# A change to a kernel

A Trainium2 kernel in Tile for eight cores. Each change is traced through the code before it is run; then its result is given, and at the end why.

## The inputs

From the reference program:

~~~python
kernel_name = 'mk_flamingo_gated_d1_seqx_r4_252ca5'
~~~

The reference program's inputs, by name, type and shape, before any split over the cores:

~~~text
x: bfloat16 [16, 100, 512]
ctx_2048: bfloat16 [16, 361, 512]
g_xattn: bfloat16 [1]
g_ffn: bfloat16 [1]
L0_xattn_Wq: bfloat16 [512, 512]
L0_xattn_Wk: bfloat16 [512, 512]
L0_xattn_Wv: bfloat16 [512, 512]
L0_ffn_router_w: bfloat16 [8, 512]
L0_ffn_w_gate_up: bfloat16 [8, 512, 2048]
L0_ffn_w_down: bfloat16 [8, 1024, 512]
L0_ffn_shared_gate_up: bfloat16 [512, 2048]
L0_ffn_shared_down: bfloat16 [1024, 512]
~~~

## The kernel

This version passes the check below.

~~~python
from concourse import bass, mybir
from concourse.masks import make_identity
BF = mybir.dt.bfloat16
F32 = mybir.dt.float32
I32 = mybir.dt.int32
AF = mybir.ActivationFunctionType
OP = mybir.AluOpType
AX = mybir.AxisListType.X
RG = [list(range(8))]
CORES = ("core_a", "core_b", "hbm")
NB = 2
N = 100
M = 361
D = 512
H = 32
E = 8
CAP = 48
S = E * CAP
MT = [(0, 121), (121, 120), (241, 120)]
ACT_EXP_LN_SET = "natural_log_exp_and_others"
SAFE_NORM2 = 240.0
def input_shard_spec():
    return {"x": (CORES, None, None), "ctx_2048": (CORES, None, None)}
def kernel(tc, ins, outs):
    nc = tc.nc
    out = outs[0]
    pid = nc.partition_id()
    with (
        tc.sbuf_pool(name="cst", bufs=1) as cst,
        tc.sbuf_pool(name="wk", bufs=2) as wk,
        tc.sbuf_pool(name="fb", bufs=1) as fb,
        tc.psum_pool(name="ps", bufs=1) as ps,
    ):
        _kernel(tc, nc, ins, out, pid, cst, wk, fb, ps)
def _kernel(tc, nc, ins, out, pid, cst, wk, fb, ps):
    V, A, G, T = nc.vector, nc.scalar, nc.gpsimd, nc.tensor
    ET = mybir.EngineType
    Wk, Wv = ins["L0_xattn_Wk"], ins["L0_xattn_Wv"]
    wk_n = cst.tile([128, 4, D], BF, name="wk_n")
    wv_n = cst.tile([128, 4, D], BF, name="wv_n")
    wq_n = cst.tile([128, 4, D], BF, name="wq_n")
    x_n = cst.tile([N, NB, D], BF, name="x_n")
    c_n = cst.tile([128, 6, D], BF, name="c_n", tag="early")
    r_n = cst.tile([E, D], BF, name="r_n")
    gx = cst.tile([128, 2], BF, name="gx")
    ctx = ins["ctx_2048"].rearrange("b m d -> (b m) d")
    def halves(w, s):
        return w.rearrange("(c p s) i -> s p c i", p=128, s=2)[s]
    nc.sync.dma_start(out=x_n[:], in_=ins["x"].rearrange("b n d -> n b d"))
    nc.sync.dma_start(out=wq_n[:], in_=ins["L0_xattn_Wq"].rearrange("(c p) i -> p c i", p=128))
    nc.sync.dma_start(out=wk_n[:, 0:2], in_=halves(Wk, 0))
    nc.sync.dma_start(out=wk_n[:, 2:4], in_=halves(Wv, 0))
    nc.sync.dma_start(out=c_n[:, 0:3], in_=ctx[0:384].rearrange("(t p) d -> p t d", p=128))
    nc.sync.dma_start(out=wv_n[:, 0:2], in_=halves(Wk, 1))
    nc.sync.dma_start(out=wv_n[:, 2:4], in_=halves(Wv, 1))
    nc.sync.dma_start(out=c_n[:, 3:5], in_=ctx[384:640].rearrange("(t p) d -> p t d", p=128))
    nc.sync.dma_start(out=c_n[:82, 5], in_=ctx[640:722])
    nc.sync.dma_start(out=r_n[:], in_=ins["L0_ffn_router_w"][:, :])
    nc.sync.dma_start(out=gx[:, 0:1], in_=ins["g_xattn"][:].unsqueeze(0).to_broadcast([128, 1]))
    nc.sync.dma_start(out=gx[:, 1:2], in_=ins["g_ffn"][:].unsqueeze(0).to_broadcast([128, 1]))
    sgu = cst.tile([128, 4, 2048], BF, name="sgu")
    sdn = cst.tile([128, 8, D], BF, name="sdn")
    egu = cst.tile([128, 4, 2048], BF, name="egu")
    edn = cst.tile([128, 8, D], BF, name="edn")
    nc.sync.dma_start(out=sgu[:], in_=ins["L0_ffn_shared_gate_up"].rearrange("(a p) f -> p a f", p=128))
    nc.sync.dma_start(out=sdn[:], in_=ins["L0_ffn_shared_down"].rearrange("(a p) f -> p a f", p=128))
    nc.sync.dma_start(out=egu[:], in_=ins["L0_ffn_w_gate_up"][bass.ds(pid, 1)].rearrange("o (a p) f -> p (o a) f", p=128))
    nc.sync.dma_start(out=edn[:], in_=ins["L0_ffn_w_down"][bass.ds(pid, 1)].rearrange("o (a p) f -> p (o a) f", p=128))
    with tc.manual_schedule(engines={ET.PE, ET.Activation, ET.DVE}):
        _compute(tc, nc, ins, out, cst, wk, fb, ps, V, A, G, T, wk_n, wv_n, wq_n, x_n, c_n, r_n, gx, sgu, sdn, egu, edn)
def _compute(tc, nc, ins, out, cst, wk, fb, ps, V, A, G, T, wk_n, wv_n, wq_n, x_n, c_n, r_n, gx, sgu, sdn, egu, edn):
    A.preload_act_table_set(ACT_EXP_LN_SET)
    def mtile(shape, dt):
        return ps.tile(shape, dt, name="m", tag="m", bufs=3)
    def stile(shape, dt):
        return ps.tile(shape, dt, name="s", tag="s", bufs=2)
    ones = cst.tile([128, D], BF, name="ones")
    V.memset(ones[:], 1.0)
    ident = cst.tile([128, 128], BF, name="ident")
    make_identity(nc, ident[:])
    eps6 = cst.tile([128, 1], F32, name="eps6")
    eps5 = cst.tile([128, 1], F32, name="eps5")
    V.memset(eps6[:], 1e-6)
    V.memset(eps5[:], 1e-5)
    pidx = cst.tile([128, 1], I32, name="pidx")
    G.iota(pidx[:], pattern=[[0, 1]], base=0, channel_multiplier=1)
    blk = cst.tile([128, 8, 16], BF, name="blk")
    ones8 = ones[:, :128].rearrange("p (a b) -> p a b", a=8)
    G.affine_select(blk[:], ones8, pattern=[[-16, 8], [0, 16]], compare_op=OP.is_ge, fill=0.0, base=0, channel_multiplier=1)
    G.affine_select(blk[:], blk[:], pattern=[[16, 8], [0, 16]], compare_op=OP.is_ge, fill=0.0, base=15, channel_multiplier=-1)
    va = cst.tile([128, 6, H, 17], BF, name="va")
    G.memset(va[:, :, :, 16:17], 1.0)
    pball = cst.tile([128, 14, 832], BF, name="pball")
    G.memset(pball[:, :, 800:832], 0.0)
    nk = cst.tile([128, NB, M], BF, name="nk")
    nq = cst.tile([128, NB * N], BF, name="nq")
    tri = cst.tile([N, N], BF, name="tri")
    G.affine_select(tri[:], ones[:N, :N], pattern=[[1, N]], compare_op=OP.is_gt, fill=0.0, base=0, channel_multiplier=-1)
    iota_c = cst.tile([N, CAP], BF, name="iota_c")
    G.iota(iota_c[:], pattern=[[1, CAP]], base=1, channel_multiplier=0, allow_small_or_imprecise_dtypes=True)
    wdesc = cst.tile([N, E], F32, name="wdesc")
    G.iota(wdesc[:], pattern=[[-1, E]], base=E, channel_multiplier=0, allow_small_or_imprecise_dtypes=True)
    warm = mtile([128, D], F32)
    for _ in range(7):
        T.matmul(warm[:], ones[:, :128], ones[:], start=True, stop=True)
    wkT = cst.tile([128, 4, D], BF, name="wkT")
    wvT = cst.tile([128, 4, D], BF, name="wvT")
    wqT = cst.tile([128, 4, D], BF, name="wqT")
    rwT = cst.tile([128, 4, E], BF, name="rwT")
    cT = cst.tile([128, 4, NB * M], BF, name="cT")
    xT = cst.tile([128, 4, NB, N], BF, name="xT")
    qbd = cst.tile([128, 4, 2, NB, N], BF, name="qbd")
    kT = cst.tile([128, 4, NB * M], BF, name="kT")
    def transpose_w(dst, src):
        p = stile([128, 4, D], BF)
        for k in range(4):
            for c in range(4):
                T.transpose(p[:, k, c * 128:(c + 1) * 128], src[:, c, k * 128:(k + 1) * 128], ident[:])
        V.tensor_copy(dst[:, 0:2], p[:, 0:2])
        A.copy(dst[:, 2:4], p[:, 2:4])
    def transpose_c(t0, engs):
        p = stile([128, 3, 4, 128], BF)
        for i in range(3):
            t = t0 + i
            sz = 128 if t < 5 else 82
            for k in range(4):
                T.transpose(p[:, i, k, :sz], c_n[:sz, t, k * 128:(k + 1) * 128], ident[:sz, :sz])
            o = cT[:, :, t * 128:t * 128 + sz]
            if engs[i] is A:
                A.copy(o, p[:, i, :, :sz])
            else:
                V.tensor_copy(o, p[:, i, :, :sz])
    def ln_apply(src, dst, st):
        mv = wk.tile([N, 2], F32, name="ln_mv")
        rs = wk.tile([N, 1], F32, name="ln_rs")
        V.bn_aggr(mv[:], st)
        A.activation(rs[:], mv[:, 1:2], AF.Ln, bias=eps5[:N])
        A.activation(rs[:], rs[:], AF.Exp, scale=-0.5)
        return mv, rs
    def k_proj(w, b, mt):
        m0, sz = MT[mt]
        c0 = b * M + m0
        p = mtile([128, D], F32)
        for k in range(4):
            T.matmul(p[:sz], cT[:, k, c0:c0 + sz], w[:, k, :], start=k == 0, stop=k == 3)
        return p
    def otile1(shape, dt):
        return ps.tile(shape, dt, name="o", tag="o", bufs=1)
    def squares(raw, shape):
        t = wk.tile(shape, BF, name="sq", bufs=4)
        A.activation(t[:], raw, AF.Square)
        return t
    def head_sum(p, sq):
        T.matmul(p, blk[:].rearrange("p h i -> p (h i)"), sq, start=True, stop=True)
    def rms(p, shape):
        ln = wk.tile(shape, F32, name="lnr")
        r = wk.tile(shape, F32, name="rr", bufs=4)
        A.activation(ln[:], p, AF.Ln, bias=eps6[:], scale=1.0 / 16)
        A.activation(r[:], ln[:], AF.Exp, scale=-0.5)
        return r
    def note_sq(acc, ap, cols, first):
        if first:
            G.tensor_mul(acc, ap, ap)
            return
        t = wk.tile([128, M], BF, name="nsq")
        G.tensor_mul(t[:, :cols], ap, ap)
        G.tensor_add(acc, acc, t[:, :cols])
    class KP:
        def __init__(self, b, cp):
            self.b, self.cs = b, (2 * cp, 2 * cp + 1)
        def proj(self, wide=False):
            if wide:
                s = stile([128, 2, 512], F32)
                self.raw = [s[:, 0, :M], s[:, 1, :M]]
            else:
                self.raw = [mtile([128, M], F32)[:] for _ in range(2)]
            self.sq = []
            for raw, c in zip(self.raw, self.cs):
                for k in range(4):
                    T.matmul(raw, wkT[:, k, c * 128:(c + 1) * 128], cT[:, k, self.b * M:self.b * M + M], start=k == 0, stop=k == 3)
                self.sq.append(squares(raw, [128, M]))
        def ss(self):
            self.r = []
            for i, t in enumerate((otile1, mtile)):
                p = t([128, M], F32)
                head_sum(p[:], self.sq[i][:])
                self.r.append(rms(p[:], [128, M]))
        def mul(self):
            for raw, c, r in zip(self.raw, self.cs, self.r):
                dst = kT[:, c, self.b * M:self.b * M + M]
                V.tensor_tensor(dst, raw, r[:], op=OP.mult)
                note_sq(nk[:, self.b], dst, M, c == 0)
    def v_evac(p, b, mt, eng):
        sz = MT[mt][1]
        o, i = va[:sz, 3 * b + mt, :, 0:16], p[:sz].rearrange("p (h d) -> p h d", d=16)
        if eng is A:
            A.copy(o, i)
        else:
            V.tensor_copy(o, i)
    def do_flag():
        mx = wk.tile([128, 3], F32, name="bmx")
        for i, (t, cols) in enumerate(((nk[:, 0], M), (nk[:, 1], M), (nq[:], NB * N))):
            p = mtile([128, M], F32)
            head_sum(p[:, :cols], t)
            V.reduce_max(mx[:, i:i + 1], p[:, :cols], axis=AX)
        indb = wk.tile([128, 3], BF, name="indb")
        V.tensor_scalar(indb[:], mx[:], SAFE_NORM2, None, op0=OP.is_gt)
        return flag_load(indb[:], 128, 3, "safe")
    def flag_load(ind, rows, cols, name):
        p = mtile([128, D], F32)
        T.matmul(p[:1, :cols], ones[:rows, 0:1], ind, start=True, stop=True)
        fl = wk.tile([1, 1], F32, name="fl")
        fli = cst.tile([1, 1], I32, name=f"fli_{name}")
        V.reduce_sum(fl[:], p[:1, :cols], axis=AX)
        V.tensor_copy(fli[:], fl[:])
        return nc.values_load(fli[:], min_val=0, max_val=512)
    x1 = cst.tile([N, NB, D], F32, name="x1")
    st2 = cst.tile([N, NB, 2, 6], F32, name="st2")
    xn2 = cst.tile([N, NB, D], BF, name="xn2")
    xn2T = cst.tile([128, NB, 4, N], BF, name="xn2T")
    tg = cst.tile([128, 2], F32, name="tg")
    units = [(b, cp, gp, mt) for b in range(NB) for cp in range(2) for gp in range(2) for mt in range(3)]
    pb = {}
    otile = {}
    def scores(u):
        b, cp, gp, mt = units[u]
        m0, sz = MT[mt]
        c0 = b * M + m0
        s = stile([128, 2, 512], F32)
        for c2 in range(2):
            for g2 in range(2):
                g = 2 * gp + g2
                c = 2 * cp + c2
                r = slice(32 * g, 32 * g + 32)
                T.matmul(s[:sz, g2, c2 * 200:c2 * 200 + 200], kT[r, c, c0:c0 + sz],
                         qbd[r, c, :, b, :], start=True, stop=True)
        pb[u] = pball[:, u % 14, :]
        A.activation(pb[u][:sz, 0:800].rearrange("p (a f) -> p a f", a=2), s[:sz, :, 0:400], AF.Exp, scale=0.25)
    def av(grp):
        b, cp, gp, _ = units[3 * grp]
        if gp == 0:
            otile[b, cp] = ps.tile([128, 16, 17], F32, name="o", tag="o", bufs=1)
        o = otile[b, cp]
        for c2 in range(2):
            for g2 in range(2):
                for j in range(2):
                    hl = 8 * c2 + 2 * (2 * gp + g2) + j
                    i0 = g2 * 400 + c2 * 200 + j * 100
                    for mt in range(3):
                        sz = MT[mt][1]
                        T.matmul(o[:, hl, :], pb[3 * grp + mt][:sz, i0:i0 + 128], va[:sz, 3 * b + mt, 16 * cp + hl, :],
                                 start=mt == 0, stop=mt == 2)
    def o_evac(b, cp):
        o = otile[b, cp]
        cs = slice(cp * 256, cp * 256 + 256)
        rc = wk.tile([N, 16], F32, name="rc")
        at = wk.tile([N, 256], F32, name="at")
        V.reciprocal(rc[:], o[:N, :, 16])
        V.tensor_mul(at[:].rearrange("p (h d) -> p h d", d=16), o[:N, :, 0:16], rc[:].unsqueeze(2).to_broadcast([N, 16, 16]))
        V.scalar_tensor_tensor(x1[:, b, cs], at[:], tg[:N, 0:1], x_n[:, b, cs], op0=OP.mult, op1=OP.add)
        V.bn_stats(st2[:, b, cp], x1[:, b, cs])
    def attention_exact(b):
        for h in range(H):
            c, g, j = h // 8, (h % 8) // 2, h % 2
            r = slice(32 * g, 32 * g + 32)
            hs = slice(16 * h, 16 * h + 16)
            p = mtile([128, D], F32)
            T.matmul(p[:N, :M], qbd[r, c, j, b, :], kT[r, c, b * M:b * M + M], start=True, stop=True)
            mx = fb.tile([N, 1], F32, name="fmx")
            V.reduce_max(mx[:], p[:N, :M], axis=AX)
            V.tensor_scalar(mx[:], mx[:], -0.25, None, op0=OP.mult)
            pe = fb.tile([N, M], BF, name="fpe")
            sm = fb.tile([N, 1], F32, name="fsm")
            A.activation(pe[:], p[:N, :M], AF.Exp, scale=0.25, bias=mx[:], accum_out=sm[:])
            V.reciprocal(sm[:], sm[:])
            V.tensor_mul(sm[:], sm[:], tg[:N, 0:1])
            pt = mtile([128, 3, 128], BF)
            pts = fb.tile([128, 3, 128], BF, name="fpts")
            for mt in range(3):
                m0, sz = MT[mt]
                T.transpose(pt[:sz, mt, :N], pe[:, m0:m0 + sz], ident[:N, :N])
                V.tensor_copy(pts[:sz, mt, :N], pt[:sz, mt, :N])
            o = mtile([128, D], F32)
            for mt in range(3):
                m0, sz = MT[mt]
                T.matmul(o[:N, :16], pts[:sz, mt, :N], va[:sz, 3 * b + mt, h, 0:16], start=mt == 0, stop=mt == 2)
            V.scalar_tensor_tensor(x1[:, b, hs], o[:N, :16], sm[:], x_n[:, b, hs], op0=OP.mult, op1=OP.add)
        for cp in range(2):
            V.bn_stats(st2[:, b, cp], x1[:, b, cp * 256:cp * 256 + 256])
    mask = cst.tile([N, NB, E], BF, name="mask")
    cm = cst.tile([N, NB, E], BF, name="cm")
    sel = cst.tile([N, NB, E, CAP], BF, name="sel")
    selT = cst.tile([128, 3, NB, N], BF, name="selT")
    xs = cst.tile([N, NB, D], BF, name="xs")
    R = {}
    def router_ln(b):
        R[b, "ln"] = ln_apply(x1[:, b], xn2[:, b], st2[:, b])
    def router_xn(b):
        mv, rs = R[b, "ln"]
        V.tensor_scalar(xn2[:, b], x1[:, b], mv[:, 0:1], rs[:], op0=OP.subtract, op1=OP.mult)
        p = mtile([128, 4, 128], BF)
        for k in range(4):
            T.transpose(p[:, k, :N], xn2[:, b, k * 128:(k + 1) * 128], ident[:N, :N])
        V.tensor_copy(xn2T[:, b], p[:, :, :N])
    def router_logits(b):
        p = mtile([128, D], F32)
        for k in range(4):
            T.matmul(p[:N, :E], xn2T[:, b, k, :], rwT[:, k, :], start=k == 0, stop=k == 3)
        mx = wk.tile([N, 1], F32, name="mx")
        V.reduce_max(mx[:], p[:N, :E], axis=AX)
        gate = wk.tile([N, 1], F32, name="gate")
        A.activation(gate[:], mx[:], AF.Exp, scale=-1.0)
        w = wk.tile([N, E], F32, name="w")
        V.scalar_tensor_tensor(w[:], p[:N, :E], mx[:], wdesc[:], op0=OP.is_equal, op1=OP.mult)
        wm = wk.tile([N, 1], F32, name="wm")
        V.reduce_max(wm[:], w[:], axis=AX)
        V.tensor_scalar(mask[:, b], w[:], wm[:], None, op0=OP.is_equal)
        R[b, "gate"] = gate
    def router_pos(b):
        gate = R[b, "gate"]
        pp = mtile([128, D], F32)
        if b:
            T.matmul(pp[:N, :E], ones[:N, :N], mask[:, 0], start=True, stop=False)
        T.matmul(pp[:N, :E], tri[:], mask[:, b], start=b == 0, stop=True)
        V.tensor_scalar(gate[:], gate[:], 1.0, None, op0=OP.add)
        V.reciprocal(gate[:], gate[:])
        V.tensor_scalar(xs[:, b], xn2[:, b], gate[:], None, op0=OP.mult)
        V.scalar_tensor_tensor(cm[:, b], pp[:N, :E], 1.0, mask[:, b], op0=OP.add, op1=OP.mult)
        V.tensor_tensor(sel[:, b], iota_c[:].unsqueeze(1).to_broadcast([N, E, CAP]),
                        cm[:, b].unsqueeze(2).to_broadcast([N, E, CAP]), op=OP.is_equal)
    def router_selT(b):
        pt = mtile([128, 4, 128], BF)
        for s in range(3):
            T.transpose(pt[:, s, :N], sel[:, b].rearrange("p e c -> p (e c)")[:, s * 128:(s + 1) * 128], ident[:N, :N])
        V.tensor_copy(selT[:, :, b, :], pt[:, 0:3, :N])
    gu0 = cst.tile([128, 8, 2, N], BF, name="gu0")
    hs = cst.tile([128, 8, NB, N], BF, name="hs")
    def shared0(j):
        p = mtile([128, 2, N], F32)
        for u in range(2):
            f0 = u * 1024 + j * 128
            for k in range(4):
                T.matmul(p[:, u], sgu[:, k, f0:f0 + 128], xn2T[:, 0, k, :], start=k == 0, stop=k == 3)
        V.tensor_copy(gu0[:, j], p[:])
    st1 = wk.tile([N, NB, 6], F32, name="st1")
    mv1 = wk.tile([N, NB, 2], F32, name="mv1")
    rs1 = wk.tile([N, NB], F32, name="rs1")
    xn = cst.tile([N, NB, D], BF, name="xn")
    for b in range(NB):
        V.bn_stats(st1[:, b], x_n[:, b])
    for b in range(NB):
        V.bn_aggr(mv1[:, b], st1[:, b])
    A.activation(rs1[:], mv1[:, :, 1], AF.Ln, bias=eps5[:N])
    A.activation(rs1[:], rs1[:], AF.Exp, scale=-0.5)
    transpose_w(wqT, wq_n)
    for b in range(NB):
        V.tensor_scalar(xn[:, b], x_n[:, b], mv1[:, b, 0:1], rs1[:, b:b + 1], op0=OP.subtract, op1=OP.mult)
    p = mtile([128, 4, 2, 128], BF)
    for b in range(NB):
        for k in range(4):
            T.transpose(p[:, k, b, :N], xn[:, b, k * 128:(k + 1) * 128], ident[:N, :N])
    V.tensor_copy(xT[:], p[:, :, :, :N])
    transpose_w(wkT, wk_n)
    qs = stile([128, 2, 512], F32)
    for c in range(4):
        for k in range(4):
            T.matmul(qs[:, c // 2, (c % 2) * 200:(c % 2) * 200 + 200], wqT[:, k, c * 128:(c + 1) * 128],
                     xT[:, k].rearrange("p b n -> p (b n)"), start=k == 0, stop=k == 3)
    qsq = [squares(qs[:, i, :400], [128, 400]) for i in range(2)]
    def c_tr(t, eng):
        sz = 128 if t < 5 else 82
        p = mtile([128, 4, 128], BF)
        for k in range(4):
            T.transpose(p[:, k, :sz], c_n[:sz, t, k * 128:(k + 1) * 128], ident[:sz, :sz])
        o = cT[:, :, t * 128:t * 128 + sz]
        if eng is A:
            A.copy(o, p[:, :, :sz])
        else:
            V.tensor_copy(o, p[:, :, :sz])
    c_tr(0, V)
    c_tr(1, A)
    c_tr(2, V)
    qr = []
    for i in range(2):
        p = mtile([128, 400], F32)
        head_sum(p[:], qsq[i][:])
        qr.append(rms(p[:], [128, 400]))
    kp = {(b, cp): KP(b, cp) for b in range(NB) for cp in range(2)}
    kp[0, 0].proj(wide=True)
    par_i = cst.tile([128, 1], I32, name="par_i")
    V.tensor_scalar(par_i[:], pidx[:], 4, 1, op0=OP.logical_shift_right, op1=OP.bitwise_and)
    par = cst.tile([128, 2], F32, name="par")
    V.tensor_copy(par[:, 1:2], par_i[:])
    V.tensor_scalar(par[:, 0:1], par[:, 1:2], -1.0, 1.0, op0=OP.mult, op1=OP.add)
    for i in range(2):
        for j in range(2):
            V.scalar_tensor_tensor(qbd[:, 2 * i:2 * i + 2, j].rearrange("p c b n -> p c (b n)"),
                                   qs[:, i, :400].rearrange("p (c f) -> p c f", c=2), par[:, j:j + 1],
                                   qr[i][:].rearrange("p (c f) -> p c f", c=2), op0=OP.mult, op1=OP.mult)
    kp[0, 0].ss()
    kp[0, 1].proj()
    kp[0, 0].mul()
    scores(0)
    kp[0, 1].ss()
    scores(1)
    kp[0, 1].mul()
    for c in range(4):
        for j in range(2):
            note_sq(nq[:], qbd[:, c, j].rearrange("p b n -> p (b n)"), NB * N, c + j == 0)
    scores(2)
    def wv_tr(i):
        p = mtile([128, 2, D], BF)
        for k2 in range(2):
            for c in range(4):
                T.transpose(p[:, k2, c * 128:(c + 1) * 128], wv_n[:, c, (2 * i + k2) * 128:(2 * i + k2 + 1) * 128], ident[:])
        V.tensor_copy(wvT[:, 2 * i:2 * i + 2], p[:])
    st = {}
    def vp(b, mt):
        st["v", b, mt] = k_proj(wvT, b, mt)
    def ve(b, mt):
        v_evac(st["v", b, mt], b, mt, V)
    def tanh_g():
        A.activation(tg[:], gx[:], AF.Exp, scale=2.0)
        V.tensor_scalar(tg[:], tg[:], 1.0, None, op0=OP.add)
        V.reciprocal(tg[:], tg[:])
        V.tensor_scalar(tg[:], tg[:], -2.0, 1.0, op0=OP.mult, op1=OP.add)
    def rw():
        pr = mtile([128, 4, 128], BF)
        for k in range(4):
            T.transpose(pr[:, k, :E], r_n[:, k * 128:(k + 1) * 128], ident[:E, :E])
        V.tensor_copy(rwT[:], pr[:, :, :E])
    flags = {}
    def flag():
        flags["safe"] = do_flag()
    fill = {
        2: [lambda: wv_tr(0), lambda: wv_tr(1)],
        3: [lambda: c_tr(3, V), lambda: c_tr(4, V)],
        4: [lambda: c_tr(5, V), kp[1, 0].proj],
        5: [lambda: vp(0, 0), kp[1, 0].ss],
        6: [lambda: ve(0, 0), kp[1, 0].mul],
        7: [kp[1, 1].proj, lambda: vp(0, 1)],
        8: [kp[1, 1].ss, lambda: ve(0, 1), tanh_g],
        9: [kp[1, 1].mul, lambda: vp(0, 2), lambda: ve(0, 2)],
        10: [lambda: av(0)],
        11: [lambda: av(1), lambda: o_evac(0, 0), lambda: vp(1, 0)],
        12: [lambda: ve(1, 0), lambda: av(2)],
        13: [lambda: av(3), lambda: o_evac(0, 1)],
        14: [lambda: vp(1, 1), lambda: ve(1, 1), lambda: router_ln(0)],
        15: [lambda: vp(1, 2), lambda: ve(1, 2), rw],
        16: [lambda: router_xn(0), lambda: av(4)],
        17: [lambda: router_logits(0)],
        18: [lambda: av(5), lambda: o_evac(1, 0)],
        19: [lambda: router_pos(0), lambda: shared0(0)],
        20: [lambda: router_selT(0), lambda: shared0(1)],
        21: [lambda: av(6), flag],
        22: [lambda: shared0(2)],
        23: [lambda: shared0(3)],
    }
    for f in fill[2]:
        f()
    for u in range(3, 24):
        scores(u)
        for f in fill[u]:
            f()
    av(7)
    shared0(4)
    o_evac(1, 1)
    with tc.If(flags["safe"] > 0):
        for b in range(NB):
            attention_exact(b)
        router_ln(0)
        router_xn(0)
        router_logits(0)
        router_pos(0)
        router_selT(0)
        for j in range(5):
            shared0(j)
    router_ln(1)
    shared0(5)
    router_xn(1)
    shared0(6)
    router_logits(1)
    shared0(7)
    def shared1(j):
        p = ps.tile([128, 2, N], F32, name="o", tag="o", bufs=1) if j % 2 else mtile([128, 2, N], F32)
        for u in range(2):
            f0 = u * 1024 + j * 128
            for k in range(4):
                T.matmul(p[:, u], sgu[:, k, f0:f0 + 128], xn2T[:, 1, k, :], start=k == 0, stop=k == 3)
        sl = wk.tile([128, S], F32, name="sl")
        A.activation(sl[:, :N], p[:, 0], AF.Silu)
        V.tensor_mul(hs[:, j, 1], sl[:, :N], p[:, 1])
    def shared_silu0():
        for q in range(2):
            js = slice(4 * q, 4 * q + 4)
            sl = wk.tile([128, 4, N], BF, name="sl0")
            A.activation(sl[:], gu0[:, js, 0], AF.Silu)
            G.tensor_mul(hs[:, js, 0], sl[:], gu0[:, js, 1])
    shared1(0)
    router_pos(1)
    shared1(1)
    snd = cst.tile([128, E, 4, CAP], BF, name="snd")
    rcv = cst.tile([128, E, 4, CAP], BF, name="rcv")
    for kk in range(2):
        p = stile([128, 2, 512], F32)
        for k2 in range(2):
            k = 2 * kk + k2
            for b in range(NB):
                T.matmul(p[:, k2, :S], xs[:, b, k * 128:(k + 1) * 128], sel[:, b].rearrange("p e c -> p (e c)"), start=b == 0, stop=b == 1)
            o, i = snd[:, :, k, :], p[:, k2, :S].rearrange("p (e c) -> p e c", c=CAP)
            if k2:
                A.copy(o, i)
            else:
                V.tensor_copy(o, i)
    with tc.collective(replica_groups=RG, shared_outs=[rcv[:]], sems=1) as cc:
        (rs,) = cc.sems
        inc = cc.remote_dma_broadcast_einops(rcv[:].rearrange("p r k c -> p r (k c)"), snd[:].rearrange("p r k c -> p r (k c)"),
                                             remote_sem=rs, rearrange="R p S c -> S p R c")
        cc.wait_inc(rs, inc, acquire=[rcv[:]])
    shared_silu0()
    for j in range(2, 8):
        shared1(j)
    router_selT(1)
    for b in range(NB):
        y = mtile([N, D], F32)
        for j in range(8):
            T.matmul(y[:], hs[:, j, b], sdn[:, j, :], start=j == 0, stop=j == 7)
        V.scalar_tensor_tensor(x1[:, b], y[:], tg[:N, 1:2], x1[:, b], op0=OP.mult, op1=OP.add)
    he = cst.tile([128, 8, S], BF, name="he", tag="early")
    for j in range(8):
        s = stile([128, 2, 512], F32)
        for u in range(2):
            f0 = u * 1024 + j * 128
            for k in range(4):
                T.matmul(s[:, u, :S], egu[:, k, f0:f0 + 128], rcv[:, :, k, :], start=k == 0, stop=k == 3)
        sl = wk.tile([128, S], F32, name="sl")
        A.activation(sl[:], s[:, 0, :S], AF.Silu)
        V.tensor_mul(he[:, j, :], sl[:], s[:, 1, :S])
    ret = []
    def down(c):
        p = mtile([128, S], F32)
        for j in range(8):
            T.matmul(p[:], edn[:, j, c * 128:(c + 1) * 128], he[:, j, :], start=j == 0, stop=j == 7)
        so = cst.tile([128, E, CAP], BF, name=f"so{c}")
        ro = cst.tile([128, E, CAP], BF, name=f"ro{c}")
        A.copy(so[:].rearrange("p e c -> p (e c)"), p[:])
        with tc.collective(replica_groups=RG, shared_outs=[ro[:]], sems=1) as cc:
            (rs,) = cc.sems
            inc = cc.remote_dma_broadcast_einops(ro[:], so[:], remote_sem=rs, rearrange="R p S c -> S p R c")
            cc.wait_inc(rs, inc, acquire=[ro[:]])
        ret.append(ro)
    ytile = {}
    def combine(c):
        hf = c // 2
        if c % 2 == 0:
            ytile[hf] = stile([N, NB, 256], F32)
        y = ytile[hf]
        pt = mtile([128, 3, 128], BF)
        flat = ret[c][:].rearrange("p e c -> p (e c)")
        for s in range(3):
            T.transpose(pt[:, s, :], flat[:, s * 128:(s + 1) * 128], ident[:])
        os = wk.tile([128, 3, 128], BF, name="os")
        V.tensor_copy(os[:], pt[:])
        for b in range(NB):
            for s in range(3):
                T.matmul(y[:, b, (c % 2) * 128:(c % 2) * 128 + 128], selT[:, s, b, :], os[:, s, :], start=s == 0, stop=s == 2)
    def final(hf):
        f0 = hf * 256
        fin = cst.tile([N, NB, 256], BF, name=f"fin{hf}")
        allf = cst.tile([N, 8, NB, 256], BF, name=f"allf{hf}")
        V.scalar_tensor_tensor(fin[:], ytile[hf][:], tg[:N, 1:2], x1[:, :, f0:f0 + 256], op0=OP.mult, op1=OP.add)
        with tc.collective(replica_groups=RG, shared_outs=[allf[:]], sems=1) as cc:
            (rs,) = cc.sems
            inc = cc.remote_dma_broadcast_einops(allf[:].rearrange("p r b d -> p r (b d)"), fin[:].rearrange("p b d -> p (b d)"),
                                                 remote_sem=rs, repeat="R p f -> S p R f")
            cc.wait_inc(rs, inc, acquire=[allf[:]])
        nc.sync.dma_start(out=out.rearrange("b n d -> n b d")[:, :, f0:f0 + 256], in_=allf[:].rearrange("p r b d -> p (r b) d"))
    down(0)
    down(1)
    down(2)
    down(3)
    combine(0)
    combine(1)
    final(0)
    combine(2)
    combine(3)
    final(1)
~~~

## The check

Each version is built for the chip and then run in the instruction-level simulator with its race detector on. The run must end, and the outputs must be finite and agree with the reference within bounds. A version can fail by a data race, a semaphore race, a deadlock, NaN or inf, wrong values, a read of memory that it has not written, or a refusal by the build. The simulator fills memory that was never written with NaN and refuses most reads of bytes that still belong to an earlier tile. Tile gives a tile its slot at its first write; tiles of one tag take their slots in the order in which the code first writes them, while other ready work may be reordered; a deadlock over slots is found when the kernel is built. The race detector takes semaphore waits and drains, with what follows from them, as order. Queue order serves between TensorE's matmuls and transposes, except in the row-tile case below; on another engine it does not order a compute instruction's write after an earlier compute instruction's read, whatever the distance. It also counts as data races, when nothing orders them, two engines on one PSUM bank and 32-partition quadrant, reads included; two matmuls from different row tiles of one tiling mode into one bank and quadrant; and two Pool instructions in which different Q7 cores both read or both write the same 16 partitions, the cores being counted from each operand's start partition. A wait on an engine's compute instruction covers its earlier compute instructions. Most reads of SBUF or PSUM bytes last written under another tensor's name are refused, padding included.

## Change 1, to the kernel above

~~~diff
--- before.py
+++ after.py
@@ -36,9 +36,9 @@
     V, A, G, T = nc.vector, nc.scalar, nc.gpsimd, nc.tensor
     ET = mybir.EngineType
     Wk, Wv = ins["L0_xattn_Wk"], ins["L0_xattn_Wv"]
-    wk_n = cst.tile([128, 4, D], BF, name="wk_n")
+    wk_n = cst.tile([128, 4, D], BF, name="wk_n", tag="wkn")
     wv_n = cst.tile([128, 4, D], BF, name="wv_n")
-    wq_n = cst.tile([128, 4, D], BF, name="wq_n")
+    wq_n = cst.tile([128, 4, D], BF, name="wq_n", tag="wqn")
     x_n = cst.tile([N, NB, D], BF, name="x_n")
     c_n = cst.tile([128, 6, D], BF, name="c_n", tag="early")
     r_n = cst.tile([E, D], BF, name="r_n")
@@ -58,7 +58,7 @@
     nc.sync.dma_start(out=r_n[:], in_=ins["L0_ffn_router_w"][:, :])
     nc.sync.dma_start(out=gx[:, 0:1], in_=ins["g_xattn"][:].unsqueeze(0).to_broadcast([128, 1]))
     nc.sync.dma_start(out=gx[:, 1:2], in_=ins["g_ffn"][:].unsqueeze(0).to_broadcast([128, 1]))
-    sgu = cst.tile([128, 4, 2048], BF, name="sgu")
+    sgu = cst.tile([128, 4, 2048], BF, name="sgu", tag="sgu")
     sdn = cst.tile([128, 8, D], BF, name="sdn")
     egu = cst.tile([128, 4, 2048], BF, name="egu")
     edn = cst.tile([128, 8, D], BF, name="edn")
@@ -88,9 +88,17 @@
     ones8 = ones[:, :128].rearrange("p (a b) -> p a b", a=8)
     G.affine_select(blk[:], ones8, pattern=[[-16, 8], [0, 16]], compare_op=OP.is_ge, fill=0.0, base=0, channel_multiplier=1)
     G.affine_select(blk[:], blk[:], pattern=[[16, 8], [0, 16]], compare_op=OP.is_ge, fill=0.0, base=15, channel_multiplier=-1)
-    va = cst.tile([128, 6, H, 17], BF, name="va")
-    G.memset(va[:, :, :, 16:17], 1.0)
-    pball = cst.tile([128, 14, 832], BF, name="pball")
+    ones4 = ones[:].rearrange("p (a b) -> p a b", a=4)
+    ssel = cst.tile([128, 4, 32], BF, name="ssel")
+    G.affine_select(ssel[:], ones4[:, :, :32], pattern=[[128, 4], [-16, 32]], compare_op=OP.is_ge, fill=0.0, base=0, channel_multiplier=1)
+    G.affine_select(ssel[:], ssel[:], pattern=[[-128, 4], [16, 32]], compare_op=OP.is_ge, fill=0.0, base=15, channel_multiplier=-1)
+    bsel = cst.tile([32, 4, 128], BF, name="bsel")
+    G.affine_select(bsel[:], ones4[:32], pattern=[[128, 4], [1, 128]], compare_op=OP.is_ge, fill=0.0, base=0, channel_multiplier=-16)
+    G.affine_select(bsel[:], bsel[:], pattern=[[-128, 4], [-1, 128]], compare_op=OP.is_ge, fill=0.0, base=15, channel_multiplier=16)
+    va = cst.tile([128, 3, NB, H, 17], BF, name="va")
+    for mt in range(3):
+        G.memset(va[:, mt, :, :, 16:17], 1.0)
+    pball = cst.tile([128, 13, 832], BF, name="pball")
     G.memset(pball[:, :, 800:832], 0.0)
     nk = cst.tile([128, NB, M], BF, name="nk")
     nq = cst.tile([128, NB * N], BF, name="nq")
@@ -109,27 +117,21 @@
     rwT = cst.tile([128, 4, E], BF, name="rwT")
     cT = cst.tile([128, 4, NB * M], BF, name="cT")
     xT = cst.tile([128, 4, NB, N], BF, name="xT")
-    qbd = cst.tile([128, 4, 2, NB, N], BF, name="qbd")
-    kT = cst.tile([128, 4, NB * M], BF, name="kT")
-    def transpose_w(dst, src):
-        p = stile([128, 4, D], BF)
-        for k in range(4):
+    qbd = cst.tile([128, NB, 4, 2, N], BF, name="qbd")
+    kT = cst.tile([128, NB, 4, M], BF, name="kT")
+    def keep_warm(n):
+        for _ in range(n):
+            w = mtile([128, D], F32)
+            T.matmul(w[:], ones[:, :128], ones[:], start=True, stop=True)
+    def transpose_half(dst, src, h, tile, eng):
+        p = tile([128, 2, D], BF)
+        for k in range(2):
             for c in range(4):
-                T.transpose(p[:, k, c * 128:(c + 1) * 128], src[:, c, k * 128:(k + 1) * 128], ident[:])
-        V.tensor_copy(dst[:, 0:2], p[:, 0:2])
-        A.copy(dst[:, 2:4], p[:, 2:4])
-    def transpose_c(t0, engs):
-        p = stile([128, 3, 4, 128], BF)
-        for i in range(3):
-            t = t0 + i
-            sz = 128 if t < 5 else 82
-            for k in range(4):
-                T.transpose(p[:, i, k, :sz], c_n[:sz, t, k * 128:(k + 1) * 128], ident[:sz, :sz])
-            o = cT[:, :, t * 128:t * 128 + sz]
-            if engs[i] is A:
-                A.copy(o, p[:, i, :, :sz])
-            else:
-                V.tensor_copy(o, p[:, i, :, :sz])
+                T.transpose(p[:, k, c * 128:(c + 1) * 128], src[:, c, (2 * h + k) * 128:(2 * h + k + 1) * 128], ident[:])
+        if eng is A:
+            A.copy(dst[:, 2 * h:2 * h + 2], p[:])
+        else:
+            V.tensor_copy(dst[:, 2 * h:2 * h + 2], p[:])
     def ln_apply(src, dst, st):
         mv = wk.tile([N, 2], F32, name="ln_mv")
         rs = wk.tile([N, 1], F32, name="ln_rs")
@@ -187,16 +189,45 @@
                 self.r.append(rms(p[:], [128, M]))
         def mul(self):
             for raw, c, r in zip(self.raw, self.cs, self.r):
-                dst = kT[:, c, self.b * M:self.b * M + M]
+                dst = kT[:, self.b, c]
                 V.tensor_tensor(dst, raw, r[:], op=OP.mult)
-                note_sq(nk[:, self.b], dst, M, c == 0)
+    class K1:
+        def __init__(self):
+            self.kr = cst.tile([128, 4, M], BF, name="kr1", tag="wqn")
+            self.sq = cst.tile([128, 4, M], BF, name="sq1", tag="wkn")
+        def proj(self, c):
+            p = mtile([128, M], F32)
+            for k in range(4):
+                T.matmul(p[:], wkT[:, k, c * 128:(c + 1) * 128], cT[:, k, M:2 * M], start=k == 0, stop=k == 3)
+            V.tensor_copy(self.kr[:, c], p[:])
+            G.tensor_mul(self.sq[:, c], self.kr[:, c], self.kr[:, c])
+        def ss(self):
+            p = otile1([32, M], F32)
+            for c in range(4):
+                T.matmul(p[:], ssel[:, c, :], self.sq[:, c], start=c == 0, stop=c == 3)
+            ln = wk.tile([32, M], F32, name="lnc")
+            self.r = wk.tile([32, M], BF, name="rc1")
+            A.activation(ln[:], p[:], AF.Ln, bias=eps6[:32], scale=1.0 / 16)
+            A.activation(self.r[:], ln[:], AF.Exp, scale=-0.5)
+        def mul(self, c):
+            rb = mtile([128, M], F32)
+            T.matmul(rb[:], bsel[:, c, :], self.r[:], start=True, stop=True)
+            V.tensor_tensor(kT[:, 1, c], self.kr[:, c], rb[:], op=OP.mult)
     def v_evac(p, b, mt, eng):
         sz = MT[mt][1]
-        o, i = va[:sz, 3 * b + mt, :, 0:16], p[:sz].rearrange("p (h d) -> p h d", d=16)
+        o, i = va[:sz, mt, b, :, 0:16], p[:sz].rearrange("p (h d) -> p h d", d=16)
         if eng is A:
             A.copy(o, i)
         else:
             V.tensor_copy(o, i)
+    def note_all():
+        for b in range(NB):
+            for c in range(4):
+                note_sq(nk[:, b], kT[:, b, c], M, c == 0)
+        for c in range(4):
+            for j in range(2):
+                for b in range(NB):
+                    note_sq(nq[:, b * N:b * N + N], qbd[:, b, c, j], N, c + j == 0)
     def do_flag():
         mx = wk.tile([128, 3], F32, name="bmx")
         for i, (t, cols) in enumerate(((nk[:, 0], M), (nk[:, 1], M), (nq[:], NB * N))):
@@ -225,16 +256,15 @@
     def scores(u):
         b, cp, gp, mt = units[u]
         m0, sz = MT[mt]
-        c0 = b * M + m0
         s = stile([128, 2, 512], F32)
         for c2 in range(2):
             for g2 in range(2):
                 g = 2 * gp + g2
                 c = 2 * cp + c2
                 r = slice(32 * g, 32 * g + 32)
-                T.matmul(s[:sz, g2, c2 * 200:c2 * 200 + 200], kT[r, c, c0:c0 + sz],
-                         qbd[r, c, :, b, :], start=True, stop=True)
-        pb[u] = pball[:, u % 14, :]
+                T.matmul(s[:sz, g2, c2 * 200:c2 * 200 + 200], kT[r, b, c, m0:m0 + sz],
+                         qbd[r, b, c].rearrange("p j n -> p (j n)"), start=True, stop=True)
+        pb[u] = pball[:, u % 13, :]
         A.activation(pb[u][:sz, 0:800].rearrange("p (a f) -> p a f", a=2), s[:sz, :, 0:400], AF.Exp, scale=0.25)
     def av(grp):
         b, cp, gp, _ = units[3 * grp]
@@ -248,7 +278,7 @@
                     i0 = g2 * 400 + c2 * 200 + j * 100
                     for mt in range(3):
                         sz = MT[mt][1]
-                        T.matmul(o[:, hl, :], pb[3 * grp + mt][:sz, i0:i0 + 128], va[:sz, 3 * b + mt, 16 * cp + hl, :],
+                        T.matmul(o[:, hl, :], pb[3 * grp + mt][:sz, i0:i0 + 128], va[:sz, mt, b, 16 * cp + hl, :],
                                  start=mt == 0, stop=mt == 2)
     def o_evac(b, cp):
         o = otile[b, cp]
@@ -259,34 +289,47 @@
         V.tensor_mul(at[:].rearrange("p (h d) -> p h d", d=16), o[:N, :, 0:16], rc[:].unsqueeze(2).to_broadcast([N, 16, 16]))
         V.scalar_tensor_tensor(x1[:, b, cs], at[:], tg[:N, 0:1], x_n[:, b, cs], op0=OP.mult, op1=OP.add)
         V.bn_stats(st2[:, b, cp], x1[:, b, cs])
-    def attention_exact(b):
-        for h in range(H):
-            c, g, j = h // 8, (h % 8) // 2, h % 2
-            r = slice(32 * g, 32 * g + 32)
-            hs = slice(16 * h, 16 * h + 16)
-            p = mtile([128, D], F32)
-            T.matmul(p[:N, :M], qbd[r, c, j, b, :], kT[r, c, b * M:b * M + M], start=True, stop=True)
-            mx = fb.tile([N, 1], F32, name="fmx")
-            V.reduce_max(mx[:], p[:N, :M], axis=AX)
-            V.tensor_scalar(mx[:], mx[:], -0.25, None, op0=OP.mult)
-            pe = fb.tile([N, M], BF, name="fpe")
-            sm = fb.tile([N, 1], F32, name="fsm")
-            A.activation(pe[:], p[:N, :M], AF.Exp, scale=0.25, bias=mx[:], accum_out=sm[:])
+    def attention_exact():
+        q8 = qbd[:].rearrange("p b c j n -> p (b c) j n")
+        k8 = kT[:].rearrange("p b c m -> p (b c) m")
+        v8 = va[:].rearrange("p t b (c h) d -> p t (b c) h d", h=8)
+        x8 = x_n[:].rearrange("p b (c f) -> p (b c) f", f=128)
+        y8 = x1[:].rearrange("p b (c f) -> p (b c) f", f=128)
+        with tc.For_i(0, 8, 1) as i:
+            sm = fb.tile([N, 8], F32, name="fsm")
+            qf = fb.tile([128, 2, N], BF, name="fq")
+            kf = fb.tile([128, M], BF, name="fk")
+            V.tensor_copy(qf[:], q8[:, bass.ds(i, 1)].rearrange("p o j n -> p (o j) n"))
+            V.tensor_copy(kf[:], k8[:, bass.ds(i, 1)].rearrange("p o m -> p (o m)"))
+            o = otile1([128, 8, 16], F32)
+            for hl in range(8):
+                r = slice(32 * (hl // 2), 32 * (hl // 2) + 32)
+                p = mtile([128, D], F32)
+                T.matmul(p[:N, :M], qf[r, hl % 2, :], kf[r], start=True, stop=True)
+                mx = fb.tile([N, 1], F32, name="fmx")
+                V.reduce_max(mx[:], p[:N, :M], axis=AX)
+                A.mul(mx[:], mx[:], -0.25)
+                pe = fb.tile([N, M], BF, name="fpe")
+                A.activation(pe[:], p[:N, :M], AF.Exp, scale=0.25, bias=mx[:], accum_out=sm[:, hl:hl + 1])
+                pt = mtile([128, 3, 128], BF)
+                pts = fb.tile([128, 3, 128], BF, name="fpts")
+                for mt in range(3):
+                    m0, sz = MT[mt]
+                    T.transpose(pt[:sz, mt, :N], pe[:, m0:m0 + sz], ident[:N, :N])
+                V.tensor_copy(pts[:120, :, :N], pt[:120, :, :N])
+                V.tensor_copy(pts[96:121, 0, :N], pt[96:121, 0, :N])
+                for mt in range(3):
+                    sz = MT[mt][1]
+                    T.matmul(o[:N, hl, :], pts[:sz, mt, :N], v8[:sz, mt, bass.ds(i, 1), hl, 0:16].rearrange("p o d -> p (o d)"),
+                             start=mt == 0, stop=mt == 2)
+            at = fb.tile([N, 8, 16], F32, name="fat")
             V.reciprocal(sm[:], sm[:])
-            V.tensor_mul(sm[:], sm[:], tg[:N, 0:1])
-            pt = mtile([128, 3, 128], BF)
-            pts = fb.tile([128, 3, 128], BF, name="fpts")
-            for mt in range(3):
-                m0, sz = MT[mt]
-                T.transpose(pt[:sz, mt, :N], pe[:, m0:m0 + sz], ident[:N, :N])
-                V.tensor_copy(pts[:sz, mt, :N], pt[:sz, mt, :N])
-            o = mtile([128, D], F32)
-            for mt in range(3):
-                m0, sz = MT[mt]
-                T.matmul(o[:N, :16], pts[:sz, mt, :N], va[:sz, 3 * b + mt, h, 0:16], start=mt == 0, stop=mt == 2)
-            V.scalar_tensor_tensor(x1[:, b, hs], o[:N, :16], sm[:], x_n[:, b, hs], op0=OP.mult, op1=OP.add)
-        for cp in range(2):
-            V.bn_stats(st2[:, b, cp], x1[:, b, cp * 256:cp * 256 + 256])
+            V.tensor_mul(at[:], o[:N], sm[:].unsqueeze(2).to_broadcast([N, 8, 16]))
+            V.scalar_tensor_tensor(y8[:, bass.ds(i, 1), :].rearrange("p o f -> p (o f)"), at[:].rearrange("p h d -> p (h d)"), tg[:N, 0:1],
+                                   x8[:, bass.ds(i, 1), :].rearrange("p o f -> p (o f)"), op0=OP.mult, op1=OP.add)
+        for b in range(NB):
+            for cp in range(2):
+                V.bn_stats(st2[:, b, cp], x1[:, b, cp * 256:cp * 256 + 256])
     mask = cst.tile([N, NB, E], BF, name="mask")
     cm = cst.tile([N, NB, E], BF, name="cm")
     sel = cst.tile([N, NB, E, CAP], BF, name="sel")
@@ -352,15 +395,22 @@
         V.bn_aggr(mv1[:, b], st1[:, b])
     A.activation(rs1[:], mv1[:, :, 1], AF.Ln, bias=eps5[:N])
     A.activation(rs1[:], rs1[:], AF.Exp, scale=-0.5)
-    transpose_w(wqT, wq_n)
+    par_i = cst.tile([128, 1], I32, name="par_i")
+    V.tensor_scalar(par_i[:], pidx[:], 4, 1, op0=OP.logical_shift_right, op1=OP.bitwise_and)
+    par = cst.tile([128, 2], F32, name="par")
+    V.tensor_copy(par[:, 1:2], par_i[:])
+    V.tensor_scalar(par[:, 0:1], par[:, 1:2], -1.0, 1.0, op0=OP.mult, op1=OP.add)
     for b in range(NB):
         V.tensor_scalar(xn[:, b], x_n[:, b], mv1[:, b, 0:1], rs1[:, b:b + 1], op0=OP.subtract, op1=OP.mult)
+    transpose_half(wqT, wq_n, 0, mtile, V)
+    transpose_half(wqT, wq_n, 1, mtile, A)
     p = mtile([128, 4, 2, 128], BF)
     for b in range(NB):
         for k in range(4):
             T.transpose(p[:, k, b, :N], xn[:, b, k * 128:(k + 1) * 128], ident[:N, :N])
     V.tensor_copy(xT[:], p[:, :, :, :N])
-    transpose_w(wkT, wk_n)
+    transpose_half(wkT, wk_n, 0, otile1, V)
+    transpose_half(wkT, wk_n, 1, mtile, A)
     qs = stile([128, 2, 512], F32)
     for c in range(4):
         for k in range(4):
@@ -385,35 +435,20 @@
         p = mtile([128, 400], F32)
         head_sum(p[:], qsq[i][:])
         qr.append(rms(p[:], [128, 400]))
-    kp = {(b, cp): KP(b, cp) for b in range(NB) for cp in range(2)}
-    kp[0, 0].proj(wide=True)
-    par_i = cst.tile([128, 1], I32, name="par_i")
-    V.tensor_scalar(par_i[:], pidx[:], 4, 1, op0=OP.logical_shift_right, op1=OP.bitwise_and)
-    par = cst.tile([128, 2], F32, name="par")
-    V.tensor_copy(par[:, 1:2], par_i[:])
-    V.tensor_scalar(par[:, 0:1], par[:, 1:2], -1.0, 1.0, op0=OP.mult, op1=OP.add)
-    for i in range(2):
-        for j in range(2):
-            V.scalar_tensor_tensor(qbd[:, 2 * i:2 * i + 2, j].rearrange("p c b n -> p c (b n)"),
-                                   qs[:, i, :400].rearrange("p (c f) -> p c f", c=2), par[:, j:j + 1],
-                                   qr[i][:].rearrange("p (c f) -> p c f", c=2), op0=OP.mult, op1=OP.mult)
-    kp[0, 0].ss()
-    kp[0, 1].proj()
-    kp[0, 0].mul()
-    scores(0)
-    kp[0, 1].ss()
-    scores(1)
-    kp[0, 1].mul()
+    kp = [KP(0, cp) for cp in range(2)]
+    k1 = K1()
+    kp[0].proj(wide=True)
     for c in range(4):
         for j in range(2):
-            note_sq(nq[:], qbd[:, c, j].rearrange("p b n -> p (b n)"), NB * N, c + j == 0)
-    scores(2)
+            V.scalar_tensor_tensor(qbd[:, :, c, j, :], qs[:, c // 2, (c % 2) * 200:(c % 2) * 200 + 200].rearrange("p (b n) -> p b n", b=NB),
+                                   par[:, j:j + 1], qr[c // 2][:, (c % 2) * 200:(c % 2) * 200 + 200].rearrange("p (b n) -> p b n", b=NB),
+                                   op0=OP.mult, op1=OP.mult)
+    kp[0].ss()
+    kp[1].proj()
+    kp[0].mul()
+    scores(0)
     def wv_tr(i):
-        p = mtile([128, 2, D], BF)
-        for k2 in range(2):
-            for c in range(4):
-                T.transpose(p[:, k2, c * 128:(c + 1) * 128], wv_n[:, c, (2 * i + k2) * 128:(2 * i + k2 + 1) * 128], ident[:])
-        V.tensor_copy(wvT[:, 2 * i:2 * i + 2], p[:])
+        transpose_half(wvT, wv_n, i, mtile, V)
     st = {}
     def vp(b, mt):
         st["v", b, mt] = k_proj(wvT, b, mt)
@@ -433,41 +468,42 @@
     def flag():
         flags["safe"] = do_flag()
     fill = {
-        2: [lambda: wv_tr(0), lambda: wv_tr(1)],
-        3: [lambda: c_tr(3, V), lambda: c_tr(4, V)],
-        4: [lambda: c_tr(5, V), kp[1, 0].proj],
-        5: [lambda: vp(0, 0), kp[1, 0].ss],
-        6: [lambda: ve(0, 0), kp[1, 0].mul],
-        7: [kp[1, 1].proj, lambda: vp(0, 1)],
-        8: [kp[1, 1].ss, lambda: ve(0, 1), tanh_g],
-        9: [kp[1, 1].mul, lambda: vp(0, 2), lambda: ve(0, 2)],
-        10: [lambda: av(0)],
-        11: [lambda: av(1), lambda: o_evac(0, 0), lambda: vp(1, 0)],
-        12: [lambda: ve(1, 0), lambda: av(2)],
-        13: [lambda: av(3), lambda: o_evac(0, 1)],
-        14: [lambda: vp(1, 1), lambda: ve(1, 1), lambda: router_ln(0)],
-        15: [lambda: vp(1, 2), lambda: ve(1, 2), rw],
-        16: [lambda: router_xn(0), lambda: av(4)],
-        17: [lambda: router_logits(0)],
-        18: [lambda: av(5), lambda: o_evac(1, 0)],
-        19: [lambda: router_pos(0), lambda: shared0(0)],
-        20: [lambda: router_selT(0), lambda: shared0(1)],
-        21: [lambda: av(6), flag],
-        22: [lambda: shared0(2)],
-        23: [lambda: shared0(3)],
+        0: [kp[1].ss],
+        1: [kp[1].mul, lambda: wv_tr(0), lambda: wv_tr(1)],
+        2: [lambda: c_tr(3, V), lambda: c_tr(4, V), lambda: c_tr(5, V)],
+        3: [lambda: vp(0, 0), lambda: ve(0, 0)],
+        4: [lambda: k1.proj(0)],
+        5: [lambda: k1.proj(1), tanh_g],
+        6: [lambda: k1.proj(2)],
+        7: [lambda: k1.proj(3)],
+        8: [lambda: vp(0, 1), lambda: ve(0, 1)],
+        9: [lambda: vp(0, 2), lambda: ve(0, 2), k1.ss, note_all],
+        10: [lambda: av(0), lambda: k1.mul(0), lambda: k1.mul(1)],
+        11: [lambda: k1.mul(2), lambda: k1.mul(3), lambda: vp(1, 0), lambda: ve(1, 0)],
+        12: [lambda: av(1), lambda: o_evac(0, 0)],
+        13: [lambda: vp(1, 1), lambda: ve(1, 1)],
+        14: [lambda: av(2)],
+        15: [lambda: vp(1, 2), lambda: ve(1, 2)],
+        16: [lambda: av(3), lambda: o_evac(0, 1)],
+        17: [rw, lambda: router_ln(0), lambda: keep_warm(3)],
+        18: [lambda: av(4), lambda: router_xn(0), lambda: keep_warm(2)],
+        19: [lambda: router_logits(0), lambda: keep_warm(2)],
+        20: [lambda: av(5), lambda: o_evac(1, 0), lambda: shared0(0)],
+        21: [lambda: router_pos(0), lambda: shared0(1)],
+        22: [lambda: av(6), flag, lambda: shared0(2)],
+        23: [lambda: router_selT(0), lambda: shared0(3)],
     }
-    for f in fill[2]:
+    for f in fill[0]:
         f()
-    for u in range(3, 24):
+    for u in range(1, 24):
         scores(u)
         for f in fill[u]:
             f()
     av(7)
+    o_evac(1, 1)
     shared0(4)
-    o_evac(1, 1)
     with tc.If(flags["safe"] > 0):
-        for b in range(NB):
-            attention_exact(b)
+        attention_exact()
         router_ln(0)
         router_xn(0)
         router_logits(0)
@@ -550,6 +586,7 @@
             cc.wait_inc(rs, inc, acquire=[ro[:]])
         ret.append(ro)
     ytile = {}
+    allfs = cst.tile([N, 2, 8, NB, 256], BF, name="allfs", tag="sgu")
     def combine(c):
         hf = c // 2
         if c % 2 == 0:
@@ -567,14 +604,14 @@
     def final(hf):
         f0 = hf * 256
         fin = cst.tile([N, NB, 256], BF, name=f"fin{hf}")
-        allf = cst.tile([N, 8, NB, 256], BF, name=f"allf{hf}")
+        allf = allfs[:, hf]
         V.scalar_tensor_tensor(fin[:], ytile[hf][:], tg[:N, 1:2], x1[:, :, f0:f0 + 256], op0=OP.mult, op1=OP.add)
-        with tc.collective(replica_groups=RG, shared_outs=[allf[:]], sems=1) as cc:
+        with tc.collective(replica_groups=RG, shared_outs=[allf], sems=1) as cc:
             (rs,) = cc.sems
-            inc = cc.remote_dma_broadcast_einops(allf[:].rearrange("p r b d -> p r (b d)"), fin[:].rearrange("p b d -> p (b d)"),
+            inc = cc.remote_dma_broadcast_einops(allf.rearrange("p r b d -> p r (b d)"), fin[:].rearrange("p b d -> p (b d)"),
                                                  remote_sem=rs, repeat="R p f -> S p R f")
-            cc.wait_inc(rs, inc, acquire=[allf[:]])
-        nc.sync.dma_start(out=out.rearrange("b n d -> n b d")[:, :, f0:f0 + 256], in_=allf[:].rearrange("p r b d -> p (r b) d"))
+            cc.wait_inc(rs, inc, acquire=[allf])
+        nc.sync.dma_start(out=out.rearrange("b n d -> n b d")[:, :, f0:f0 + 256], in_=allf.rearrange("p r b d -> p (r b) d"))
     down(0)
     down(1)
     down(2)
~~~

### Trace

**Step 1. Inventory, in diff order.**
- `wk_n` gets tag "wkn", `wq_n` tag "wqn", `sgu` tag "sgu".
- New masks `ssel` [128,4,32] and `bsel` [32,4,128]. `va` becomes [128,3,NB,H,17]; `pball` goes from 14 to 13 slots.
- `qbd` becomes [128,NB,4,2,N] and `kT` [128,NB,4,M]. `keep_warm` and `transpose_half` (m or o tags) replace the s-tag transposes.
- `KP.mul` loses its `note_sq`. `K1` is new, with `kr1` on "wqn", `sq1` on "wkn", and PSUM on o and m.
- `note_all` collects all the norm squares.
- `scores` and `av` are re-indexed, with modulus 13.
- `attention_exact` becomes a `For_i` over 8 blocks.
- The `par` code moves up. `kp` covers batch 0 only. `fill` is rescheduled.
- `allfs` takes tag "sgu", 16 KiB per partition.

**Step 2. Mask arithmetic.** `ssel` keeps 0 <= p + 128c - 16h <= 15, so h = (128c+p)//16. `bsel` keeps 0 <= 128c + j - 16h <= 15, its transpose. At c=3, p=127 the head is 511//16 = 31, inside 32. The Pool operands all start at partition 0, so each Q7 core serves the same partitions in both passes.

**Step 3. PSUM tags.** Tag m holds 3 banks, s holds 2 x 2 banks, o holds 1: 8 in all. `transpose_half` uses [128,2,512] bf16 = 2048 bytes, one bank. Is m held too long? `kp[1].proj` takes two, its `ss` takes the third, and `kp[1].mul` in fill 1 frees the pair before `wv_tr(0)` asks for another. `qs` is freed by the eight `qbd` writes, issued before `scores(0)`; the wide tile is freed by `kp[0].mul`, before `scores(1)`. No cycle appears.

**Step 4. The o tag.** Order of first writes: `wkT` half, `kp[0].ss`, `kp[1].ss`, `k1.ss` (fill 9), then `av(0)` (10). The pair `av(0)`/`av(1)` is evacuated in 12, `av(2)`/`av(3)` in 16, `av(4)`/`av(5)` in 20, and the last after `av(7)`. Each new o tile comes after the previous reader in program order.

**Step 5. `pball` with 13 slots.** `scores(13)` overwrites unit 0, which `av(0)` read in fill 10. `scores(16)` overwrites unit 3, read in 12. `scores(19)` overwrites unit 6, read in 14. `scores(22)` overwrites unit 9, read in 16. The widest read is 700:828, inside 832, and 800:832 is zeroed for all 13.

**Step 6. `kr1` and `sq1` on old weight slots.** They need 4 x 361 x 2 = 2888 bytes against 4096. `wq_n` and `wk_n` are last read by transposes before `qs`; `k1.proj(0)` first writes in fill 4. Each `c` plane is fully written before `G.tensor_mul` or the matmul reads it.

**Step 7. Who writes `kT`, and when?** There are two writers. `KP.mul` has `dst = kT[:, self.b, c]`, and `kp = [KP(0, cp) for cp in range(2)]`, so only batch 0: c=0,1 before `scores(0)` and c=2,3 in fill 1. Batch 1 is written only by `V.tensor_tensor(kT[:, 1, c], self.kr[:, c], rb[:], op=OP.mult)` in `K1.mul`.

`K1.mul` calls: `10: [lambda: av(0), lambda: k1.mul(0), lambda: k1.mul(1)]` and `11: [lambda: k1.mul(2), lambda: k1.mul(3), ...]`. For `scores` that suffices: the first batch-1 unit is u=12.

**Step 8. Who else reads batch 1 of `kT`?** `note_all` loops `for b in range(NB)` and `for c in range(4)`, calling `note_sq(nk[:, b], kT[:, b, c], M, c == 0)`. It sits in `9: [lambda: vp(0, 2), lambda: ve(0, 2), k1.ss, note_all]`.

The first four trips (b=0, c=0..3) read planes written by fill 1. The fifth trip (b=1, c=0) is `G.tensor_mul(nk[:,1], kT[:,1,0], kT[:,1,0])`. By that point `k1.ss` has produced only `self.r`; no `k1.mul` call has been made. Trips six to eight (c=1..3) likewise read planes whose writers come in fills 10 and 11.

**Step 9. Could dependency tracking or reordering save it?** GpSimd is outside `manual_schedule`, so its instructions may move. However, dependencies follow the order in which the code records accesses: the read of `kT[:,1,c]` is recorded first, the write later. That makes a write-after-read edge, so `k1.mul` must wait for the Pool read. The read is therefore ordered before the write on every schedule.

Does an earlier write cover those bytes? `kT` has its own default tag in `cst`, with no memset, and batch 0 covers only `kT[:,0]`. The tile has a slot through batch 0, but 4 x 361 elements per partition of batch 1 are never written. In the old code each `note_sq` on a plane of `kT` followed its own `V.tensor_tensor` inside `mul`; that pairing is gone.

**Step 10. Consequence.** The Pool multiply reads unwritten SBUF, NaN-filled. `nk[:,1]` becomes NaN, and `do_flag` in fill 22 would carry it through `head_sum`. The read comes first.

**Step 11. Remaining places.**
- `attention_exact`: (b c) merges cleanly in `va`, since 32 x 17 = 4 x 136. The second evacuation starts at partition 96 and covers row 120. Row tiles write separate m tiles, with DVE and ACT reads between reuses.
- `keep_warm` tiles are written and never read.
- `allfs` is 2 x 8 x 2 x 256 x 2 = 16384 bytes, equal to `sgu`, whose last reader is `shared1(7)`, ahead of `final(0)`. How the builder hands over such a slot for a collective is not printed.
- No new operand breaks a rule found here.

**Step 12. Weighing.** The unwritten read of `kT[:,1,c]` in `note_all` is certain on every schedule and precedes the fallback block and `allfs`. NaN downstream is its consequence. The forecast is failure by a read of never-written memory.

Verdict before the run: it reads memory that it has not written, or goes out of bounds (chance of passing: 3 in 100).

### Result

The version read memory that it had not written, or went out of bounds.

~~~text
concourse.bass_interp.WorkerFailure: Worker process crashed during simulation: 1 (exit code 1), 2 (exit code 1), 3 (exit code 1), 4 (exit code 1), 5 (exit code 1), 6 (exit code 1), 7 (exit code 1), 8 (exit code 1)
Worker 1 raised RuntimeError: Attempt to read data for sbuf tensor kT_194 (id: 39) accessed memory that's uninitialized
(The other workers' errors are in this exception's `raised`, and on stderr.)
~~~

## Trying a fix

Steps 7 to 9 found this fault. kT_194 in worker 1's message is the tile `kT`: `note_all` in fill 9 reads `kT[:, 1, c]` before `k1.mul` writes it in fills 10 and 11. All 8 workers crash; only worker 1's text is printed.

~~~diff
--- before.py
+++ after.py
@@ -478,7 +478,7 @@
         7: [lambda: k1.proj(3)],
         8: [lambda: vp(0, 1), lambda: ve(0, 1)],
-        9: [lambda: vp(0, 2), lambda: ve(0, 2), k1.ss, note_all],
+        9: [lambda: vp(0, 2), lambda: ve(0, 2), k1.ss],
         10: [lambda: av(0), lambda: k1.mul(0), lambda: k1.mul(1)],
-        11: [lambda: k1.mul(2), lambda: k1.mul(3), lambda: vp(1, 0), lambda: ve(1, 0)],
+        11: [lambda: k1.mul(2), lambda: k1.mul(3), note_all, lambda: vp(1, 0), lambda: ve(1, 0)],
         12: [lambda: av(1), lambda: o_evac(0, 0)],
         13: [lambda: vp(1, 1), lambda: ve(1, 1)],
~~~

After `k1.mul(3)` all eight planes of `kT` are written, so every Pool read gets a write to wait for. `flag` in fill 22 still comes later, and no slot or byte is added. What the first fault may have hidden is the loop in `attention_exact` and the handover of the `sgu` slot to `allfs` under a collective. Both look ordered, so a pass is likely. Chance of passing: 85 in 100.

The patched version passed the check.

The pass confirms that no refusal of `kT` remains and that the code kept from the change passes this check; the patched version was not run on a chip. The patch cures the fault, and all of the change stays. It gives up the earlier place of the batch-0 and `nq` squares, which need nothing from `k1.mul`. Splitting `note_all` by batch would keep them early. Whether the run took the fallback loop is not shown.

## Why change 1 failed

The deciding rule is the refusal of memory never written, stated in the check. Before the change, `KP.mul` issued each `note_sq` on `kT` directly after the `V.tensor_tensor` that wrote the same plane of `kT`, for both batches, so every such square had its write recorded ahead of it.

Without such a refusal the multiply would take whatever those bytes held, so batch 1's part of the `SAFE_NORM2` test would be meaningless, and the exact fallback could be skipped when needed or taken when not. Outputs on ordinary inputs might still agree (not run).

The trace in hindsight. The forecast was right. Steps 7 to 9 decided it, and they hold. Recounted: 2888 bytes against 4096, 700:828 inside 832, unit 12 as the first of batch 1, 16384 bytes for `allfs` and `sgu`; all hold. The NaN of step 10 never formed, since the simulator refused the read, which that step itself places first. Step 11 left open how the builder hands the `sgu` slot to `allfs`; the failing run shows nothing of it at run time, but the patched version keeps those lines and passes, which settles it for the check.

To carry over. When a change gathers per-tile side computations into one call or reschedules their producers, list for each slice the call reads the fill step that writes it, and check that this write is recorded before the call. Within one fill step, the place in the list decides.
